# A change to a kernel

A Trainium2 kernel in raw Bass. Each change is traced through the code before it is run; then its result is given, and at the end why.

## The inputs

The reference program's inputs, by name, type and shape:

~~~text
x: float32 [4096, 256]
adj: int32 [4096, 4096]
L0_gnn_W: float32 [4, 256, 64]
L0_gnn_a: float32 [4, 128]
L0_gnn_b: float32 [4, 64]
L1_gnn_W: float32 [256, 256]
L1_gnn_b: float32 [256]
L1_gnn_a: float32 [256, 1]
L2_gnn_W: float32 [256, 256]
L2_gnn_a: float32 [512, 1]
L2_gnn_wtrans: float32 [512, 256]
L3_gnn_W: float32 [4, 256, 64]
L3_gnn_a: float32 [4, 128, 1]
~~~

## The kernel

This version passes the check below. Parts that the changes do not touch are left out, as marked.

~~~python
import concourse.bass as bass
from concourse import mybir
from contextlib import ExitStack
f32 = mybir.dt.float32
f32r = mybir.dt.float32r
bf16 = mybir.dt.bfloat16
fp16 = mybir.dt.float16
i32 = mybir.dt.int32
ALU = mybir.AluOpType
ACT = mybir.ActivationFunctionType
AXX = mybir.AxisListType.X
P = 128
N = 4096
D = 256
H = 4
O = D // H
T = N // P
B = 512
NB = N // B
TB = B // P
CH = 8
NC = T // CH
G = 4
E1 = D + 1
E2 = D + 2
EH = O + 1
QB, QZ = 3, 2
EZ = (QB + QZ) * EH
ZSCALE = 128.0
SC = D + 2 * H
EPS = 1e-5
BIG = 2.0 ** 125
def program(nc, x, adj, W0, a0, b0, W1, b1, a1, W2, a2, wtrans, W3, a3, out):
    RMAX = bass.bass_isa.ReduceOp.max
    ctx = ExitStack()
    with ctx:
        def tensors(scope):
            return lambda name, shape, dt: scope.enter_context(nc.sbuf_tensor(name, shape, dt))
        held = []
        def sem(name):
            held.append(nc.alloc_semaphore(name))
            return held[-1]
# ... lines 43 to 45 left out
                def _(pool):
                    nc.clear_and_free_semaphores(held)
            held.clear()
        def at(tile, i):
            return tile[(slice(None), bass.ds(i, 1)) + (slice(None),) * (len(tile.shape) - 2)].squeeze(1)
        def linker(eng, counter):
            count = [0]
            def link(ins, base=None):
                count[0] += 1
                ins.then_inc(counter, 1)
                eng.wait_ge(counter, count[0] if base is None else base + count[0])
            return link, count
        maskT = nc.dram_tensor("maskT_scratch", [NB, P, T * B], bf16, kind="Internal").ap()
        rows = nc.dram_tensor("rows_scratch", [H, N], f32, kind="Internal").ap()
        proj = nc.dram_tensor("proj_scratch", [2, P, 2 * SC], f32, kind="Internal").ap()
        sb = tensors(ctx)
        x_sb = sb("x_sb", [P, T, D], f32)
        identb = sb("identb", [P, P], bf16)
        zerob = sb("zerob", [P, P], bf16)
        mone = sb("mone", [P, TB], f32)
        sd = sb("sd", [P, T, 2 * H], f32)
# ... lines 67 to 71 left out
        colsum = sb("colsum", [P, 2, T], f32)
        acc = [ctx.enter_context(nc.psum_tensor(f"acc{i}", [P, 512], f32)) for i in range(4)]
        tp = [ctx.enter_context(nc.psum_tensor(f"tp{i}", [P, 512], f32)) for i in range(2)]
        fo = [ctx.enter_context(nc.psum_tensor(f"fo{i}", [P, 512], f32)) for i in range(2)]
        def setup():
# ... lines 77 to 81 left out
            with ExitStack() as scope, nc.Block() as block:
# ... lines 83 to 87 left out
                tmp = sb("tmp_s", [P, H, O], f32)
                ones = sb("ones_s", [P, P], f32)
                ident = sb("ident_s", [P, P], f32)
                @block.sync
                def _(sp):
                    for i, W in ((0, W0), (1, W3)):
                        for k in range(2):
                            sp.dma_start(wcat[i][:, k, 0:D].rearrange("p (h o) -> p h o", h=H),
                                         W[:, k * P:(k + 1) * P, :].rearrange("h p o -> p h o")).then_inc(w_loaded, 16)
                    sp.dma_start(w2s[:, :, :], W2.rearrange("(k p) o -> p k o", k=2)).then_inc(w_loaded, 16)
                    sp.dma_start(av[0][:, :, :], a0.partition_broadcast(P)).then_inc(w_loaded, 16)
                    sp.dma_start(av[1][:, :, :], a3.rearrange("h e z -> h (e z)").partition_broadcast(P)).then_inc(w_loaded, 16)
                    sp.dma_start(a2s[:, :], a2.rearrange("e z -> (e z)").partition_broadcast(P)).then_inc(w_loaded, 16)
                    sp.wait_ge(setup_done, 24)
                    for i in range(2):
                        sp.dma_start(proj[i], wcat[i][:, :, :].rearrange("p k c -> p (k c)")).then_inc(proj_stored, 16)
                    sp.wait_ge(proj_stored, 32)
                @block.scalar
                def _(act):
                    act.dma_start(x_sb[:, :, :], x.rearrange("(t p) d -> p t d", p=P)).then_inc(x_loaded, 16)
                    act.wait_ge(x_loaded, 16)
                @block.gpsimd
                def _(pool):
                    nc.gpsimd.memset(zerob[:, :], 0.0)
                    nc.gpsimd.memset(mone[:, :], -1.0)
                    nc.gpsimd.memset(ones[:, :], 1.0).then_inc(const_ready, 1)
                    pool.wait_ge(const_ready, 1)
                    nc.gpsimd.affine_select(out=ident[:, :], in_=ones[:, :], compare_op=ALU.is_equal, fill=0.0,
                                            base=0, pattern=[[-1, P]], channel_multiplier=1).then_inc(const_ready, 1)
                    pool.wait_ge(const_ready, 2)
                    nc.gpsimd.tensor_copy(identb[:, :], ident[:, :])
                @block.vector
                def _(dve):
                    link, _ = linker(dve, setup_done)
                    dve.wait_ge(w_loaded, 16 * 8)
                    for i in range(2):
                        for k in range(2):
                            for q in range(2):
                                link(nc.vector.tensor_tensor(tmp[:, :, :], wcat[i][:, k, 0:D].rearrange("p (h o) -> p h o", h=H),
                                                             av[i][:, :, q * O:(q + 1) * O], ALU.mult))
                                link(nc.vector.reduce_sum(wcat[i][:, k, D + H * q:D + H * (q + 1)], tmp[:, :, :], AXX))
                    tmp2 = tmp[:, :, :].rearrange("p h o -> p (h o)")
                    for k in range(2):
# ... lines 131 to 215 stand in the diff
            id_ready = sem(f"id_ready{l}")
            var_ready = sem(f"var_ready{l}")
            rstd_ready = sem(f"rstd_ready{l}")
            norm_ready = sem(f"norm_ready{l}")
            h_ready = sem(f"h_ready{l}")
            tr_done = sem(f"tr_done{l}")
            ht_ready = sem(f"ht_ready{l}")
            feat_done = sem(f"feat_done{l}")
            fo_free = sem(f"fo_free{l}")
            th_in = sem(f"th_in{l}")
            th_ready = sem(f"th_ready{l}")
            th_used = sem(f"th_used{l}")
            dots_used = sem(f"dots_used{l}")
# ... lines 229 to 234 stand in the diff
                hbuf = sb(f"hbuf{l}", [P, G, D], f32)
                hT = sb(f"hT{l}", [P, G, 2, P], f32)
                st6 = sb(f"st6_{l}", [P, T, 6], f32)
                mean = sb(f"mean{l}", [P, T], f32)
                gap = sb(f"gap{l}", [P, T], f32)
                vare = sb(f"vare{l}", [P, T], f32)
                rstd = sb(f"rstd{l}", [P, T], f32)
                nmr = sb(f"nmr{l}", [P, T], f32)
                bias = sb(f"bias{l}", [P, D], f32) if l < 2 else None
                a1_bc = sb("a1_bc", [P, D], f32) if l == 1 else None
                thin = sb("thin", [P, G, D], f32) if l == 1 else None
                th = sb("th", [P, G, D], f32) if l == 1 else None
                dots = sb("dots", [P, G, D], f32) if l == 1 else None
                junk = sb("dots_copy", [P, G, D], f32) if l == 1 else None
                NW = {0: 2, 1: 3, 2: 0, 3: 1}[l]
                @block.sync
                def _(sp):
# ... lines 252 to 260 stand in the diff
                    if l == 1:
                        nc.vector.memset(keep["F"][:, :, D:E1], 1.0)
                    elif l == 2:
                        for q, value in ((0, 1.0), (1, 0.0)):
                            nc.vector.memset(keep["X"][:, :, q, D:D + 1].bitcast(f32), value)
                            nc.vector.memset(keep["X"][:, :, q, D + 1:E2].bitcast(f32), 0.0)
                    else:
                        nc.vector.memset(keep["F"][:, :, :, O:EH], 1.0)
                    with dve.Fori(0, T) as t:
                        nc.vector.bn_stats(at(st6, t), at(x_sb, t)).then_inc(stat, 1)
                    dve.wait_ge(stat, T)
                    link, _ = linker(dve, chain)
                    link(nc.vector.tensor_tensor(gap[:, :], st6[:, :, 1], st6[:, :, 4], ALU.subtract))
                    link(nc.vector.scalar_tensor_tensor(out=vare[:, :], in0=gap[:, :], scalar=0.25, in1=gap[:, :],
                                                        op0=ALU.mult, op1=ALU.mult))
                    link(nc.vector.tensor_tensor(gap[:, :], st6[:, :, 2], st6[:, :, 5], ALU.add))
                    link(nc.vector.scalar_tensor_tensor(out=vare[:, :], in0=gap[:, :], scalar=1.0 / D, in1=vare[:, :],
                                                        op0=ALU.mult, op1=ALU.add))
                    link(nc.vector.tensor_tensor(mean[:, :], st6[:, :, 1], st6[:, :, 4], ALU.add))
                    nc.vector.tensor_scalar(vare[:, :], vare[:, :], EPS, None, ALU.add).then_inc(var_ready, 1)
                    dve.wait_ge(rstd_ready, 1)
                    nc.vector.scalar_tensor_tensor(out=nmr[:, :], in0=mean[:, :], scalar=-0.5, in1=rstd[:, :],
# ... lines 283 to 382 stand in the diff
            all_ready = sem(f"all_ready{l}")
            sub_ready = sem(f"sub_ready{l}")
            exp_ready = sem(f"exp_ready{l}")
            rr_ready = sem(f"rr_ready{l}")
            rt_done = sem(f"rt_done{l}")
            rT_ready = sem(f"rT_ready{l}")
            mh_ready = sem(f"mh_ready{l}")
            mean_done = sem(f"mean_done{l}")
            rows_stored = sem(f"rows_stored{l}")
            w_loaded = sem(f"wm_loaded{l}")
            bv_ready = sem(f"bv_ready{l}")
            zf_ready = sem(f"zf_ready{l}")
# ... lines 395 to 400 left out
            with ExitStack() as scope, nc.Block() as block:
                sb = tensors(scope)
                ident = sb(f"identm{l}", [P, P], f32)
                ones = sb(f"ones{l}", [P, P], f32)
                wr = sb(f"wm{l}", [P, 2, SC], f32)
# ... lines 406 to 412 left out
                if l != 2:
# ... lines 414 to 417 left out
                    Zh = Z[:, :, :, :].bitcast(fp16)
                @block.vector
                def _(dve):
                    link, count = linker(dve, chain)
                    nc.vector.tensor_copy(ident[:, :], identb[:, :])
                    nc.vector.memset(ones[:, :], 1.0)
                    if l == 2:
                        link(nc.vector.tensor_scalar(sd[:, :, 2:3], sd[:, :, 1:2], -1.0, None, ALU.mult))
                        nc.vector.reduce_max(red[:, 0:2], sd[:, :, 1:3].rearrange("p t h -> p h t"), AXX).then_inc(red_ready, 1)
                    else:
                        nc.vector.reduce_max(red[:, :], sd[:, :, H:2 * H].rearrange("p t h -> p h t"), AXX).then_inc(red_ready, 1)
                    link(nc.vector.reduce_sum(mh[:, :], colsum[:, :, :], AXX))
                    for k in range(2):
                        nc.vector.tensor_scalar(mhb[:, k, :], ones[:, :], mh[:, k:k + 1], 1.0 / N,
                                                ALU.mult, ALU.mult).then_inc(mh_ready, 1)
                    dve.wait_ge(all_ready, 1)
                    if l == 2:
                        nc.vector.tensor_tensor(dsh[:, :, 0:2], sd[:, :, 1:3],
                                                allred[:, 0:2].unsqueeze(1).to_broadcast([P, T, 2]), ALU.subtract).then_inc(sub_ready, 1)
# ... lines 437 to 439 left out
                    else:
                        nc.vector.tensor_tensor(dsh[:, :, :], sd[:, :, H:2 * H],
                                                allred[:, :].unsqueeze(1).to_broadcast([P, T, H]), ALU.subtract).then_inc(sub_ready, 1)
# ... lines 443 to 446 left out
                    nc.vector.tensor_copy(rT[0:NR, :], tp[0][0:NR, 0:P]).then_inc(rT_ready, 1)
                    if l != 2:
                        dve.wait_ge(exp_ready, 1)
                        nc.vector.tensor_tensor(bv[:, :, :], bco[:, :, :], vco[:, :, :], ALU.mult).then_inc(bv_ready, 1)
                        dve.wait_ge(bv_ready, 1)
                        nc.vector.tensor_scalar(vco[:, :, :], vco[:, :, :], ZSCALE, None, ALU.mult).then_inc(bv_ready, 1)
# ... lines 453 to 459 left out
                    else:
                        nc.vector.memset(meanbc[:, :, O:EH], 1.0)
                        nc.vector.tensor_copy(meanbc[:, :, 0:O], fo[0][:, 0:D].rearrange("p (h o) -> p h o", h=H))
                        dve.sem_inc(zf_free, G)
                        with dve.Fori(0, T // G) as t0:
                            for p in range(G):
# ... lines 466 to 469 left out
                                nc.vector.tensor_tensor(rest[:, p, :, :], bf[:, p, :, :], at(Z, t)[:, :, 0:EH],
                                                        ALU.subtract).then_inc(rest_ready, 1)
                            for p in range(G):
                                t = t0 * G + p
                                dve.wait_ge(second, t + 1)
                                nc.vector.tensor_tensor(at(Z, t)[:, :, 2 * EH:3 * EH], rest[:, p, :, :], at(Z, t)[:, :, EH:2 * EH],
                                                        ALU.subtract).then_inc(zf_free, 1)
                @block.gpsimd
                def _(pool):
                    pool.wait_ge(red_ready, 1)
                    nc.gpsimd.partition_all_reduce(allred[:, 0:n], red[:, 0:n], P, RMAX).then_inc(all_ready, 1)
                    if l != 2:
                        pool.wait_ge(bv_ready, 2)
                        with pool.Fori(0, T // G) as t0:
                            for p in range(G):
                                t = t0 * G + p
                                pool.wait_ge(zf_free, t + 1)
                                pool.sem_inc(bv_ready, 1)
                                nc.gpsimd.tensor_tensor(zf[:, p, :, :], at(F, t), at(vco, t).unsqueeze(2).to_broadcast([P, H, EH]), ALU.mult)
                                nc.gpsimd.tensor_tensor(bf[:, p, :, :], at(F, t), at(bv, t).unsqueeze(2).to_broadcast([P, H, EH]),
                                                        ALU.mult).then_inc(zf_ready, 1)
                @block.scalar
                def _(act):
                    act.wait_ge(sub_ready, 2)
                    if l == 2:
                        nc.scalar.activation(rr[:, 0:2, :], ssh[:, 0:2, :], ACT.Exp, scale=-0.8).then_inc(rr_ready, 1)
                        nc.scalar.activation(bco[:, :, 0:2], dsh[:, :, 0:2], ACT.Exp, scale=0.8)
                        nc.scalar.activation(vco[:, :, 0:2], dsh[:, :, 0:2], ACT.Exp, scale=0.2)
                    else:
                        nc.scalar.activation(rr[:, :, :], ssh[:, :, :], ACT.Exp, scale=-0.8).then_inc(rr_ready, 1)
                        nc.scalar.activation(bco[:, :, :], dsh[:, :, :], ACT.Exp, scale=0.8)
                        nc.scalar.activation(vco[:, :, :], dsh[:, :, :], ACT.Exp, scale=0.2).then_inc(exp_ready, 1)
                        with act.Fori(0, T // G) as t0:
                            for p in range(G):
                                t = t0 * G + p
                                act.wait_ge(zf_ready, t + 1)
                                nc.scalar.activation(at(Zh, t)[:, :, QB * EH:(QB + 1) * EH], zf[:, p, :, :], ACT.Copy).then_inc(first, 1)
                                nc.scalar.activation(at(Z, t)[:, :, 0:EH], bf[:, p, :, :], ACT.Copy).then_inc(first, 1)
                            for p in range(G):
                                t = t0 * G + p
                                act.wait_ge(rest_ready, t + 1)
                                nc.scalar.activation(at(Z, t)[:, :, EH:2 * EH], rest[:, p, :, :], ACT.Copy).then_inc(second, 1)
                @block.tensor
                def _(pe):
                    pe.wait_ge(mh_ready, 2)
                    if l != 2:
                        pe.wait_ge(w_loaded, 16)
                    for k in range(2):
                        if l == 2:
                            last = nc.tensor.matmul(fo[0][:, k * P:(k + 1) * P], mhb[:, k, :], ident[:, :], start=True, stop=True)
                        else:
                            last = nc.tensor.matmul(fo[0][:, 0:D], mhb[:, k, :], wr[:, k, 0:D], start=(k == 0), stop=(k == 1))
                    last.then_inc(mean_done, 1)
                    pe.wait_ge(rr_ready, 1)
                    nc.tensor.transpose(tp[0][0:NR, 0:P], rr[:, :, :].rearrange("p h t -> p (h t)")[:, 0:NR], ident[:, :]).then_inc(rt_done, 1)
                @block.sync
                def _(sp):
                    if l != 2:
                        sp.dma_start(wr[:, :, :].rearrange("p k c -> p (k c)"), proj[0 if l == 0 else 1]).then_inc(w_loaded, 16)
                    sp.wait_ge(rT_ready, 1)
                    sp.dma_start(rows.rearrange("h (t p) -> (h t) p", p=P)[0:NR, :], rT[0:NR, :]).then_inc(rows_stored, 16)
                    sp.wait_ge(rows_stored, 16)
        def gat(l, Z):
# ... lines 533 to 545 left out
            sp_step = sem(f"sp_step{l}")
            flag_turn = sem(f"flag_turn{l}")
            with ExitStack() as scope, nc.Block() as block:
                sb = tensors(scope)
                mask = sb(f"mask{l}", [P, T, B], bf16)
# ... lines 551 to 590 left out
                def _(act):
                    act.sem_inc(acc_free, TB)
                    def step(n, h, jp, slot):
                        act.wait_ge(used, n + 1)
                        for q in range(2):
                            last = nc.scalar.activation(cut[:, slot, 0, q, :], rbc[:, h % 2, :], ACT.Sigmoid,
                                                        bias=bco[:, bass.ds(jp * 2 + q, 1), h:h + 1].squeeze(1), scale=-BIG)
# ... lines 598 to 715 left out
                def _(dve):
                    nc.vector.reduce_max(red[:, :], e[:, 0, :], AXX).then_inc(red_ready, 1)
                    dve.wait_ge(all_ready, 1)
                    nc.vector.tensor_scalar(w[:, :], e[:, 0, :], allred[:, :], None, ALU.subtract).then_inc(sub_ready, 1)
                    dve.wait_ge(exp_ready, 1)
                    nc.vector.scalar_tensor_tensor(out=w[:, :], in0=e[:, 1, :], scalar=0.0, in1=w[:, :],
                                                   op0=ALU.not_equal, op1=ALU.mult).then_inc(w_ready, 1)
                    nc.vector.memset(Z1[:, :, :, E1:E2].bitcast(f32), 0.0)
                    with dve.Fori(0, T // G) as t0:
                        for p in range(G):
                            t = t0 * G + p
                            dve.wait_ge(hi_ready, t + 1)
                            nc.vector.scalar_tensor_tensor(out=Z1[:, bass.ds(t, 1), 1, 0:E1].squeeze(1), in0=at(F, t),
                                                           scalar=w[:, bass.ds(t, 1)],
                                                           in1=Z1[:, bass.ds(t, 1), 0, 0:E1].squeeze(1).bitcast(f32),
                                                           op0=ALU.mult, op1=ALU.subtract)
                @block.gpsimd
                def _(pool):
                    pool.wait_ge(red_ready, 1)
                    nc.gpsimd.partition_all_reduce(allred[:, :], red[:, :], P, RMAX).then_inc(all_ready, 1)
                @block.scalar
                def _(act):
                    act.wait_ge(sub_ready, 1)
                    nc.scalar.activation(w[:, :], w[:, :], ACT.Exp).then_inc(exp_ready, 1)
                    act.wait_ge(w_ready, 1)
                    with act.Fori(0, T // G) as t0:
                        for p in range(G):
                            t = t0 * G + p
                            nc.scalar.activation(Z1[:, bass.ds(t, 1), 0, 0:E1].squeeze(1), at(F, t), ACT.Copy,
                                                 scale=w[:, bass.ds(t, 1)]).then_inc(hi_ready, 1)
# ... lines 746 to 763 left out
                def _(sp):
                    def load_mask(b, c):
                        sp.dma_start(mask[:, c * CH:(c + 1) * CH, :], maskd[bass.ds(b, 1), :, c * CH:(c + 1) * CH, :].squeeze(0)
                                     ).then_inc(mask_loaded[c], 16)
                    for c in range(NC):
                        load_mask(0, c)
                    with sp.Fori(0, NB - 1) as b:
                        for c in range(NC):
                            sp.wait_ge(wide_ready, b * T + (c + 1) * CH)
                            sp.sem_inc(sp_step, 1)
                            load_mask(b + 1, c)
                @block.scalar
                def _(act):
                    with act.Fori(0, NB) as b:
                        for c in range(NC):
                            act.wait_ge(mask_loaded[c], 16 * b + 16)
                            act.sem_inc(act_step, 1)
                            with act.Fori(0, CH // R) as it:
                                for k in range(R):
                                    t = it * R + c * CH + k
                                    act.wait_ge(wide_used, b * T + t + 1)
                                    nc.scalar.activation(wide[:, k, :], at(mask, t), ACT.Copy).then_inc(wide_ready, 1)
# ... lines 786 to 840 left out
        def signed_attention(X):
# ... lines 842 to 863 left out
            with ExitStack() as scope, nc.Block() as block:
# ... lines 865 to 948 left out
                def _(act):
                    act.sem_inc(acc_free, TB)
                    def highs(u, s, t0, count):
                        with act.Fori(0, count // R) as it:
                            for k in range(R):
# ... lines 954 to 956 left out
                                nc.scalar.activation(Ghi[:, k, :], fac[:, k, :], ACT.Copy,
                                                     scale=vco[:, bass.ds(t, 1), s:s + 1].squeeze(1)).then_inc(hi_ready, 1)
# ... lines 959 to 991 left out
                def _(pe):
                    pe.sem_inc(used, R)
# ... lines 994 to 1001 left out
                    def products(u, t0, count):
                        with pe.Fori(0, count // R) as it:
                            for k in range(R):
                                t = it * R + t0 + k
                                for w, q in ((Ghi, 0), (Ghi, 1), (Glo, 0)):
# ... lines 1007 to 1010 left out
                                    for i in range(TB):
                                        last = nc.tensor.matmul(acc[i][:, 0:E2], w[:, k, i * P:(i + 1) * P],
                                                                X[:, bass.ds(t, 1), q, :].squeeze(1),
                                                                start=False, stop=False, skip_group_check=True)
                                last.then_inc(used, 1)
                    def closed():
                        for i in range(TB):
                            last = edge(i, False)
                        last.then_inc(acc_ready, 1)
                    def project(b):
                        pe.wait_ge(norm_ready, 2 * b + 2)
                        for i in range(TB + 1):
                            if i < TB:
                                for s in range(2):
                                    for k in range(2):
                                        last = nc.tensor.transpose(tp[i % 2][:, (s * 2 + k) * P:(s * 2 + k + 1) * P],
                                                                   e[:, s, i, k * P:(k + 1) * P], ident[:, :])
                                last.then_inc(turned, 1)
                            if i > 0:
                                pe.wait_ge(t_ready, b * TB + i)
                                p = (i - 1) % 2
                                for k in range(4):
                                    last = nc.tensor.matmul(fo[p][:, 0:D], eT[:, p, k, :], wt[:, k, :], start=(k == 0), stop=(k == 3))
                                last.then_inc(y_ready, 1)
# ... lines 1035 to 1050 left out
                def _(pool):
                    pool.sem_inc(elu_free, 2)
                    K = 5
                    def normalise(u, s):
# ... lines 1055 to 1057 left out
                        pool.sem_inc(flag_turn, 1)
# ... lines 1059 to 1062 left out
                        link(nc.gpsimd.tensor_tensor(es, es, fm[:, :, :], ALU.add), u * K)
                        link(nc.gpsimd.tensor_tensor(rc[:, :], es[:, :, D], mone[:, :], ALU.pow), u * K)
                        nc.gpsimd.tensor_tensor(es[:, :, 0:D], es[:, :, 0:D], rc[:, :].unsqueeze(2).to_broadcast([P, TB, D]),
                                                ALU.mult).then_inc(norm_ready, 1)
                        pool.wait_ge(norm_ready, u + 1)
                        pool.sem_inc(chain, 1)
                    def add(b):
                        for i in range(TB):
                            n = b * TB + i
                            pool.wait_ge(neg_ready, n + 1)
                            nc.gpsimd.tensor_tensor(neg[:, i % 2, :], neg[:, i % 2, :], mone[:, 0:1].to_broadcast([P, D]), ALU.add).then_inc(add_step, 1)
                            pool.wait_ge(add_step, 3 * n + 1)
                            nc.gpsimd.tensor_tensor(pos[:, i % 2, :], pos[:, i % 2, :], neg[:, i % 2, :], ALU.add).then_inc(add_step, 1)
                            pool.wait_ge(add_step, 3 * n + 2)
                            xs = x_sb[:, bass.ds(n, 1), :].squeeze(1)
                            nc.gpsimd.tensor_tensor(xs, xs, pos[:, i % 2, :], ALU.add).then_inc(add_step, 1)
                            pool.wait_ge(add_step, 3 * n + 3)
                            pool.sem_inc(elu_free, 1)
                    normalise(0, 0)
                    normalise(1, 1)
                    with pool.Fori(0, NB - 1) as b:
                        add(b)
                        normalise(b * 2 + 2, 0)
                        normalise(b * 2 + 3, 1)
                    add(NB - 1)
        def layer2():
            with ExitStack() as scope:
                X = tensors(scope)("X2", [P, T, 2, E2], f32r)
                features(2, None, 2, {"X": X})
                factors(2)
                signed_attention(X)
        def store_x():
            stored = sem("stored")
            with nc.Block() as block:
                @block.sync
                def _(sp):
                    sp.dma_start(out.rearrange("(t p) d -> p t d", p=P), x_sb[:, :, :]).then_inc(stored, 16)
                    sp.wait_ge(stored, 16)
        def gat_layer(l, bias):
            with ExitStack() as scope:
                Z = tensors(scope)(f"Z{l}", [P, T, H, EZ], bf16)
                with ExitStack() as inner:
                    F = tensors(inner)(f"F{l}", [P, T, H, EH], f32)
                    def load_w(sp, wr, b_, _, loaded):
# ... lines 1107 to 1117 stand in the diff
        clear_semaphores()
        layer2()
        clear_semaphores()
        gat_layer(3, None)
        store_x()
_INS = ["x", "adj", "L0_gnn_W", "L0_gnn_a", "L0_gnn_b", "L1_gnn_W", "L1_gnn_b", "L1_gnn_a",
        "L2_gnn_W", "L2_gnn_a", "L2_gnn_wtrans", "L3_gnn_W", "L3_gnn_a"]
def kernel(**inputs):
    import numpy as _np
    import concourse.bacc as _bacc
    from concourse import mybir as _mybir
    from concourse.bass_utils import run_bass_kernel_spmd as _run
# ... lines 1130 to 1135 left out
    args.append(nc.dram_tensor("out_x", (N, D), f32, kind="ExternalOutput").ap())
# ... lines 1137 to 1139 left out
~~~

## The check

Each version is built for the chip and then run in the instruction-level simulator with its race detector on. The run must end, and the outputs must be finite and agree with the reference within bounds. A version can fail by a data race, a semaphore race, a deadlock, NaN or inf, wrong values, a read of memory that it has not written, or a refusal by the build. The simulator fills memory that was never written with NaN and refuses most reads of bytes that still belong to an earlier tile.

## Change 1, to the kernel above

~~~diff
--- before.py
+++ after.py
@@ -131,85 +131,66 @@
                         for q in range(2):
                             link(nc.vector.tensor_tensor(tmp2, w2s[:, k, :], a2s[:, q * D:(q + 1) * D], ALU.mult))
                             link(nc.vector.reduce_sum(wa2[:, k, q:q + 1], tmp2, AXX))
-        def build_mask():
-            adj_loaded = [sem(f"adj_loaded{s}") for s in range(2)]
-            cast_done = sem("cast_done")
-            turned = sem("turned")
-            copied = sem("copied")
-            stored = [sem(f"mask_stored{s}") for s in range(2)]
-            half_free = sem("half_free")
-            sp_step = sem("sp_step_mask")
-            adj_t = adj.rearrange("(t p) j -> t p j", p=P)
-            slots = [tp[0], tp[1], fo[0], fo[1]]
-            with ExitStack() as scope, nc.Block() as block:
+        class MaskBuild:
+            def __init__(self, scope, stage):
                 sb = tensors(scope)
-                adj_sb = sb("adj_sb", [P, 2, N], i32)
-                adj16 = sb("adj16", [P, NC, CH * P], bf16)
-                stage = sb("stage", [P, 2, T, B], bf16)
-                def row_tiles(eng, body, after=None):
-                    with eng.Fori(0, NB // 2) as pair:
-                        for s in range(2):
-                            b = pair * 2 + s
-                            for it in range(TB):
-                                body(b * TB + it, b, s, it)
-                            if after:
-                                after(b, s)
-                @block.sync
-                def _(sp):
-                    def load(t, b, s, it):
-                        sp.wait_ge(cast_done, NC * t + NC)
-                        sp.sem_inc(sp_step, 1)
-                        sp.dma_start(adj_sb[:, it % 2, :], adj_t[bass.ds(t, 1)].squeeze(0)).then_inc(adj_loaded[it % 2], 16)
-                    row_tiles(sp, load)
-                @block.scalar
-                def _(act):
-                    act.sem_inc(cast_done, 2 * NC)
-                    def cast(t, b, s, it):
-                        act.wait_ge(adj_loaded[it % 2], 8 * (b * TB + it - it % 2) + 16)
-                        for c in range(NC):
-                            act.wait_ge(turned, t * NC + c + 1)
-                            nc.scalar.activation(adj16[:, c, :], adj_sb[:, it % 2, c * CH * P:(c + 1) * CH * P],
-                                                 ACT.Relu).then_inc(cast_done, 1)
-                    row_tiles(act, cast)
-                @block.tensor
-                def _(pe):
-                    pe.sem_inc(turned, NC)
-                    def turn(t, b, s, it):
-                        for c in range(NC):
-                            pe.wait_ge(cast_done, t * NC + c + 1 + 2 * NC)
-                            pe.wait_ge(copied, t * NC + c + 1)
-                            for q in range(CH):
-                                last = nc.tensor.transpose(slots[c][:, :].bitcast(bf16)[:, q * P:(q + 1) * P],
-                                                           adj16[:, c, q * P:(q + 1) * P], identb[:, :])
-                            last.then_inc(turned, 1)
-                    row_tiles(pe, turn)
-                @block.vector
-                def _(dve):
-                    dve.sem_inc(copied, NC)
-                    def copy(t, b, s, it):
-                        if it == 0:
-                            dve.wait_ge(half_free, b + 1)
-                        for c in range(NC):
-                            dve.wait_ge(turned, t * NC + c + 1 + NC)
-                            nc.vector.tensor_scalar(stage[:, s, c * CH:(c + 1) * CH, it * P:(it + 1) * P],
-                                                    slots[c][:, :].bitcast(bf16).rearrange("p (q i) -> p q i", q=CH),
-                                                    0.0, None, ALU.is_gt).then_inc(copied, 1)
-                    row_tiles(dve, copy)
-                @block.gpsimd
-                def _(pool):
-                    pool.sem_inc(half_free, 2)
-                    with pool.Fori(0, NB // 2) as pair:
-                        for s in range(2):
-                            b = pair * 2 + s
-                            pool.wait_ge(copied, (b * TB + TB) * NC + NC)
-                            pool.sem_inc(sp_step, 1)
-                            pool.dma_start(maskT[bass.ds(b, 1)].squeeze(0), stage[:, s, :, :].rearrange("p t i -> p (t i)")
-                                           ).then_inc(stored[s], 16)
-                            pool.wait_ge(stored[s], 16 * pair + 16)
-                            pool.sem_inc(half_free, 1)
-        def features(l, load_w, n, keep):
-            tps = [tp[0], tp[1], acc[0], acc[1]]
-            fos = [fo[0], fo[1], acc[2], acc[3]]
+                self.stage = stage
+                self.adj_sb = sb("adj_sb", [P, 2, N], i32)
+                self.adj16 = sb("adj16", [P, NC, CH * P], bf16)
+                self.slots = [tp[0], tp[1]]
+                self.adj_loaded = [sem(f"adj_loaded{s}") for s in range(2)]
+                self.cast_done = sem("cast_done")
+                self.turned = sem("turned")
+                self.copied = sem("copied")
+                self.half_free = sem("half_free")
+                self.stored = [sem(f"mask_stored{s}") for s in range(2)]
+                self.sp_step = sem("sp_step_mask")
+            def load(self, sp):
+                adj_t = adj.rearrange("(t p) j -> t p j", p=P)
+                with sp.Fori(0, T // 2) as pair:
+                    for p in range(2):
+                        t = pair * 2 + p
+                        sp.wait_ge(self.cast_done, NC * t + NC)
+                        sp.sem_inc(self.sp_step, 1)
+                        sp.dma_start(self.adj_sb[:, p, :], adj_t[bass.ds(t, 1)].squeeze(0)).then_inc(self.adj_loaded[p], 16)
+            def cast(self, act, b, s):
+                for it in range(TB):
+                    t = b * TB + it
+                    act.wait_ge(self.adj_loaded[it % 2], 8 * (t - it % 2) + 16)
+                    for c in range(NC):
+                        act.wait_ge(self.turned, t * NC + c + 1)
+                        nc.scalar.activation(self.adj16[:, c, :], self.adj_sb[:, it % 2, c * CH * P:(c + 1) * CH * P],
+                                             ACT.Relu).then_inc(self.cast_done, 1)
+            def turn(self, pe, b, s):
+                for it in range(TB):
+                    t = b * TB + it
+                    for c in range(NC):
+                        pe.wait_ge(self.cast_done, t * NC + c + 1 + 2 * NC)
+                        pe.wait_ge(self.copied, t * NC + c + 1)
+                        for q in range(CH):
+                            last = nc.tensor.transpose(self.slots[c % 2][:, :].bitcast(bf16)[:, q * P:(q + 1) * P],
+                                                       self.adj16[:, c, q * P:(q + 1) * P], identb[:, :])
+                        last.then_inc(self.turned, 1)
+            def copy(self, dve, b, s):
+                for it in range(TB):
+                    t = b * TB + it
+                    if it == 0:
+                        dve.wait_ge(self.half_free, b + 1)
+                    for c in range(NC):
+                        dve.wait_ge(self.turned, t * NC + c + 1 + NC)
+                        nc.vector.tensor_scalar(self.stage[:, s, c * CH:(c + 1) * CH, it * P:(it + 1) * P],
+                                                self.slots[c % 2][:, :].bitcast(bf16).rearrange("p (q i) -> p q i", q=CH),
+                                                0.0, None, ALU.is_gt).then_inc(self.copied, 1)
+            def store(self, pool, b, s):
+                pool.wait_ge(self.copied, (b * TB + TB) * NC + 2)
+                pool.sem_inc(self.sp_step, 1)
+                pool.dma_start(maskT[bass.ds(b, 1)].squeeze(0), self.stage[:, s, :, :].rearrange("p t i -> p (t i)")
+                               ).then_inc(self.stored[s], 16)
+                pool.wait_ge(self.stored[s], 8 * (b - s) + 16)
+                pool.sem_inc(self.half_free, 1)
+        def features(l, load_w, n, keep, stage=None):
+            tps = [fo[p // 2][:, p % 2 * D:(p % 2 + 1) * D] for p in range(G)]
+            fos = acc
             stat = sem(f"stat{l}")
             chain = sem(f"norm_chain{l}")
             w_loaded = sem(f"wr_loaded{l}")
@@ -229,6 +210,7 @@
             x_biased = sem(f"x_biased{l}")
             with ExitStack() as scope, nc.Block() as block:
                 sb = tensors(scope)
+                mask = MaskBuild(scope, stage) if stage is not None else None
                 wr = sb(f"wr{l}", [P, 2, n], f32) if l != 2 else wa2
                 ident = sb(f"ident{l}", [P, P], f32)
                 mhalf = sb(f"mhalf{l}", [P, T], f32)
@@ -252,9 +234,13 @@
                     if NW:
                         load_w(sp, wr, bias, a1_bc, w_loaded)
                         sp.wait_ge(w_loaded, 16 * NW)
+                    if mask:
+                        mask.load(sp)
                 @block.vector
                 def _(dve):
                     dve.sem_inc(fo_free, G)
+                    if mask:
+                        dve.sem_inc(mask.copied, 2)
                     if l == 1:
                         dve.sem_inc(th_used, G)
                     nc.vector.tensor_copy(ident[:, :], identb[:, :]).then_inc(id_ready, 1)
@@ -283,100 +269,122 @@
                                                    op0=ALU.mult, op1=ALU.mult).then_inc(norm_ready, 1)
                     if NW:
                         dve.wait_ge(w_loaded, 16 * NW)
-                    with dve.Fori(0, T // G) as t0:
-                        for p in range(G):
-                            t = t0 * G + p
-                            dve.wait_ge(feat_done, t + G + 1)
-                            if l == 1:
-                                dve.wait_ge(th_used, t + 1)
-                                nc.vector.tensor_tensor(thin[:, p, :], fos[p][:, 0:D], bias[:, :], ALU.add).then_inc(th_in, 1)
-                                nc.vector.tensor_copy(at(keep["F"], t)[:, 0:D], fos[p][:, 0:D]).then_inc(fo_free, 1)
-                            elif l == 2:
-                                hi = keep["X"][:, bass.ds(t, 1), 0, 0:D].squeeze(1)
-                                nc.vector.tensor_copy(hi, hbuf[:, p, :]).then_inc(th_in, 1)
-                                nc.vector.tensor_copy(at(sd, t)[:, 0:2], fos[p][:, 0:2])
-                                dve.wait_ge(th_in, t + 1)
-                                nc.vector.tensor_tensor(keep["X"][:, bass.ds(t, 1), 1, 0:D].squeeze(1), hbuf[:, p, :],
-                                                        hi.bitcast(f32), ALU.subtract).then_inc(fo_free, 1)
-                            else:
-                                nc.vector.tensor_copy(at(keep["F"], t)[:, :, 0:O], fos[p][:, 0:D].rearrange("p (h o) -> p h o", h=H))
-                                nc.vector.tensor_copy(at(sd, t), fos[p][:, D:SC]).then_inc(fo_free, 1)
-                        if l == 1:
+                    with dve.Fori(0, T // G // 2) as pair:
+                        for s in range(2):
+                            t0 = pair * 2 + s
                             for p in range(G):
                                 t = t0 * G + p
-                                dve.wait_ge(th_ready, t + 1)
-                                dve.wait_ge(dots_used, t + 1)
-                                nc.vector.tensor_tensor(dots[:, p, :], th[:, p, :], a1_bc[:, :], ALU.mult).then_inc(th_used, 1)
+                                dve.wait_ge(feat_done, t + G + 1)
+                                if l == 1:
+                                    dve.wait_ge(th_used, t + 1)
+                                    nc.vector.tensor_tensor(thin[:, p, :], fos[p][:, 0:D], bias[:, :], ALU.add).then_inc(th_in, 1)
+                                    nc.vector.tensor_copy(at(keep["F"], t)[:, 0:D], fos[p][:, 0:D]).then_inc(fo_free, 1)
+                                elif l == 2:
+                                    hi = keep["X"][:, bass.ds(t, 1), 0, 0:D].squeeze(1)
+                                    nc.vector.tensor_copy(hi, hbuf[:, p, :]).then_inc(th_in, 1)
+                                    nc.vector.tensor_copy(at(sd, t)[:, 0:2], fos[p][:, 0:2])
+                                    dve.wait_ge(th_in, t + 1)
+                                    nc.vector.tensor_tensor(keep["X"][:, bass.ds(t, 1), 1, 0:D].squeeze(1), hbuf[:, p, :],
+                                                            hi.bitcast(f32), ALU.subtract).then_inc(fo_free, 1)
+                                else:
+                                    nc.vector.tensor_copy(at(keep["F"], t)[:, :, 0:O], fos[p][:, 0:D].rearrange("p (h o) -> p h o", h=H))
+                                    nc.vector.tensor_copy(at(sd, t), fos[p][:, D:SC]).then_inc(fo_free, 1)
+                            if l == 1:
+                                for p in range(G):
+                                    t = t0 * G + p
+                                    dve.wait_ge(th_ready, t + 1)
+                                    dve.wait_ge(dots_used, t + 1)
+                                    nc.vector.tensor_tensor(dots[:, p, :], th[:, p, :], a1_bc[:, :], ALU.mult).then_inc(th_used, 1)
+                            if mask:
+                                mask.copy(dve, t0, s)
                 @block.gpsimd
                 def _(pool):
                     nc.gpsimd.memset(mhalf[:, :], -0.5).then_inc(x_biased, 1)
                     pool.wait_ge(x_biased, 1)
                     pool.wait_ge(var_ready, 1)
                     nc.gpsimd.tensor_tensor(rstd[:, :], vare[:, :], mhalf[:, :], ALU.pow).then_inc(rstd_ready, 1)
-                    if l == 0:
+                    if mask:
+                        pool.sem_inc(mask.half_free, 2)
                         pool.wait_ge(w_loaded, 16 * NW)
-                        with pool.Fori(0, T) as t:
-                            pool.wait_ge(h_ready, t + 1)
-                            pool.sem_inc(x_biased, 1)
-                            nc.gpsimd.tensor_tensor(at(x_sb, t), at(x_sb, t), bias[:, :], ALU.add)
+                        with pool.Fori(0, T // G // 2) as pair:
+                            for s in range(2):
+                                t0 = pair * 2 + s
+                                for p in range(G):
+                                    t = t0 * G + p
+                                    pool.wait_ge(h_ready, t + 1)
+                                    pool.sem_inc(x_biased, 1)
+                                    nc.gpsimd.tensor_tensor(at(x_sb, t), at(x_sb, t), bias[:, :], ALU.add)
+                                mask.store(pool, t0, s)
                 @block.scalar
                 def _(act):
                     act.sem_inc(ht_ready, G)
+                    if mask:
+                        act.sem_inc(mask.cast_done, 2 * NC)
                     if l == 1:
                         act.sem_inc(dots_used, G)
                     act.wait_ge(norm_ready, 1)
-                    with act.Fori(0, T // G) as t0:
-                        for p in range(G):
-                            t = t0 * G + p
-                            act.wait_ge(tr_done, t + 1)
-                            if l == 2:
-                                act.wait_ge(fo_free, t + 1)
-                            nc.scalar.activation(hbuf[:, p, :], at(x_sb, t), ACT.Relu, bias=nmr[:, bass.ds(t, 1)],
-                                                 scale=rstd[:, bass.ds(t, 1)]).then_inc(h_ready, 1)
-                        for p in range(G):
-                            t = t0 * G + p
-                            act.wait_ge(tr_done, t + G + 1)
-                            act.wait_ge(feat_done, t + 1)
-                            for k in range(2):
-                                last = nc.scalar.activation(hT[:, p, k, :], tps[p][:, k * P:(k + 1) * P], ACT.Copy,
-                                                            accum_out=colsum[:, k, bass.ds(t, 1)])
-                            last.then_inc(ht_ready, 1)
-                        if l == 1:
+                    with act.Fori(0, T // G // 2) as pair:
+                        for s in range(2):
+                            t0 = pair * 2 + s
                             for p in range(G):
                                 t = t0 * G + p
-                                act.wait_ge(th_in, t + 1)
-                                act.wait_ge(th_used, t + 1)
-                                nc.scalar.activation(th[:, p, :], thin[:, p, :], ACT.Tanh,
-                                                     accum_out=keep["e"][:, 1, bass.ds(t, 1)]).then_inc(th_ready, 1)
+                                act.wait_ge(tr_done, t + 1)
+                                if l == 2:
+                                    act.wait_ge(fo_free, t + 1)
+                                nc.scalar.activation(hbuf[:, p, :], at(x_sb, t), ACT.Relu, bias=nmr[:, bass.ds(t, 1)],
+                                                     scale=rstd[:, bass.ds(t, 1)]).then_inc(h_ready, 1)
                             for p in range(G):
                                 t = t0 * G + p
-                                act.wait_ge(th_used, t + G + 1)
-                                nc.scalar.activation(junk[:, p, :], dots[:, p, :], ACT.Copy,
-                                                     accum_out=keep["e"][:, 0, bass.ds(t, 1)]).then_inc(dots_used, 1)
+                                act.wait_ge(tr_done, t0 * G + (p | 1) + G + 1)
+                                act.wait_ge(feat_done, t + 1)
+                                for k in range(2):
+                                    last = nc.scalar.activation(hT[:, p, k, :], tps[p][:, k * P:(k + 1) * P], ACT.Copy,
+                                                                accum_out=colsum[:, k, bass.ds(t, 1)])
+                                last.then_inc(ht_ready, 1)
+                            if l == 1:
+                                for p in range(G):
+                                    t = t0 * G + p
+                                    act.wait_ge(th_in, t + 1)
+                                    act.wait_ge(th_used, t + 1)
+                                    nc.scalar.activation(th[:, p, :], thin[:, p, :], ACT.Tanh,
+                                                         accum_out=keep["e"][:, 1, bass.ds(t, 1)]).then_inc(th_ready, 1)
+                                for p in range(G):
+                                    t = t0 * G + p
+                                    act.wait_ge(th_used, t + G + 1)
+                                    nc.scalar.activation(junk[:, p, :], dots[:, p, :], ACT.Copy,
+                                                         accum_out=keep["e"][:, 0, bass.ds(t, 1)]).then_inc(dots_used, 1)
+                            if mask:
+                                mask.cast(act, t0, s)
                 @block.tensor
                 def _(pe):
                     pe.sem_inc(tr_done, G)
+                    if mask:
+                        pe.sem_inc(mask.turned, NC)
                     pe.sem_inc(feat_done, G)
                     pe.wait_ge(id_ready, 1)
                     if NW:
                         pe.wait_ge(w_loaded, 16 * NW)
-                    with pe.Fori(0, T // G) as t0:
-                        for p in range(G):
-                            t = t0 * G + p
-                            pe.wait_ge(h_ready, t + 1)
-                            pe.wait_ge(ht_ready, t + 1)
-                            for k in range(2):
-                                last = nc.tensor.transpose(tps[p][:, k * P:(k + 1) * P],
-                                                           hbuf[:, p, k * P:(k + 1) * P], ident[:, :])
-                            last.then_inc(tr_done, 1)
-                        for p in range(G):
-                            t = t0 * G + p
-                            pe.wait_ge(ht_ready, t + G + 1)
-                            pe.wait_ge(fo_free, t + 1)
-                            for k in range(2):
-                                last = nc.tensor.matmul(fos[p][:, 0:n], hT[:, p, k, :], wr[:, k, 0:n],
-                                                        start=(k == 0), stop=(k == 1))
-                            last.then_inc(feat_done, 1)
+                    with pe.Fori(0, T // G // 2) as pair:
+                        for s in range(2):
+                            t0 = pair * 2 + s
+                            for p in range(G):
+                                t = t0 * G + p
+                                pe.wait_ge(h_ready, t + 1)
+                                pe.wait_ge(ht_ready, t0 * G + (p | 1) + 1)
+                                for k in range(2):
+                                    last = nc.tensor.transpose(tps[p][:, k * P:(k + 1) * P],
+                                                               hbuf[:, p, k * P:(k + 1) * P], ident[:, :])
+                                last.then_inc(tr_done, 1)
+                            for p in range(G):
+                                t = t0 * G + p
+                                pe.wait_ge(ht_ready, t + G + 1)
+                                pe.wait_ge(fo_free, t + 1)
+                                for k in range(2):
+                                    last = nc.tensor.matmul(fos[p][:, 0:n], hT[:, p, k, :], wr[:, k, 0:n],
+                                                            start=(k == 0), stop=(k == 1))
+                                last.then_inc(feat_done, 1)
+                            if mask:
+                                mask.turn(pe, t0, s)
         def factors(l, F=None, Z=None):
             chain = sem(f"chain{l}")
             red_ready = sem(f"red_ready{l}")
@@ -1107,11 +1115,11 @@
                         sp.dma_start(wr[:, :, :].rearrange("p k c -> p (k c)"), proj[0 if l == 0 else 1]).then_inc(loaded, 16)
                         if bias is not None:
                             sp.dma_start(b_[:, :], bias.rearrange("h o -> (h o)").partition_broadcast(P)).then_inc(loaded, 16)
-                    features(l, load_w, SC, {"F": F})
+                    stage = Z[:, :, :, :].rearrange("p t h e -> p (t h e)")[:, 0:2 * T * B].rearrange("p (s t i) -> p s t i", s=2, t=T)
+                    features(l, load_w, SC, {"F": F}, stage if l == 0 else None)
                     factors(l, F, Z)
                 gat(l, Z)
         setup()
-        build_mask()
         gat_layer(0, b0)
         clear_semaphores()
         layer1()
~~~

### Trace

1. The diff in order.
 - `build_mask` becomes class `MaskBuild`: `adj_sb`, `adj16`, nine semaphores, `slots` cut from four banks to `tp[0]`, `tp[1]`; `stage` is passed in.
 - `features`: `tps` become halves of `fo[0]`, `fo[1]`; `fos` become `acc[0..3]`.
 - sync: `mask.load`. vector: `sem_inc(mask.copied, 2)`, paired loop, `mask.copy`.
 - gpsimd: `half_free` preset, paired loop, `mask.store`. scalar: `cast_done` preset, `tr_done` threshold with `p | 1`, `mask.cast`. tensor: `turned` preset, `ht_ready` threshold with `p | 1`, `mask.turn`.
 - `gat_layer`: `stage` is a view of `Z`, only for `l == 0`; the `build_mask()` call goes.

2. Loop counts. T = 32, G = 4, TB = 4, NB = 8, NC = 4. `T // G // 2` is 4 pairs, so `t0` runs 0..7 and equals both the feature group and the mask block b. `b * TB + it` covers 0..31, and `load` covers the same 32 tiles.

3. Does the `stage` view fit in `Z`? EH = 65 and EZ = 5 * 65 = 325, so a row has 32 * 4 * 325 = 41600 bf16 elements. The slice takes 2 * 32 * 512 = 32768 of them. `Z` is opened in `gat_layer` before `features`, and its printed writers and readers are in `factors` and `gat`, whose blocks come later. The features phase writes `keep["F"]`, another tensor. The pool waits `stored[s]` for every store, so no DMA still reads `stage` when its stream ends.

4. SBUF bytes per partition at layer 0's features. x_sb 32768, identb and zerob 512, mone 16, sd 1024, colsum 256: 34576. Z 83200 and F 33280: 151056. adj_sb 2 * 4096 * 4 = 32768 and adj16 8192: 192016. wr 2112, ident 512, mhalf 128: 194768. hbuf 4096, hT 4096, st6 768: 203728. Five [P, 32] vectors 640 and bias 1024: 205392. The Trainium skill gives about 208 KiB usable, leaving about 7400. Lines 67 to 71 are left out; the persistent names visible elsewhere, such as `bco` and `vco` at 512 each, are small. The total cannot be completed, but nothing printed exceeds the limit.

5. Loads and casts. `cast_done` starts at 8. `load` t = 0 needs 4, t = 1 needs 8, t = 2 needs 12, which is tile 0's four casts, freeing slot 0. Last, t = 31 needs 128 = 8 + 120, tiles 0..29. `cast` waits `8 * (t - it % 2) + 16`: t = 0 gives 16, t = 2 gives 32 on slot 0, t = 3 gives 32 on slot 1, t = 31 gives 256 = 16 * 16. Each wait asks for all DMAs issued on that slot so far, and the next is held back by the casts. `adj16[c]`: t = 1, c = 0 needs `turned` 5, the preset 4 plus chunk 0.

6. Are two mask banks enough with `copied` preset to 2? Let n = 4t + c; slot is c % 2 = n % 2 since NC is even. `turn` waits `copied` >= n + 1, hence n - 1 copies finished, chunks 0..n-2. Chunk n - 2 is exactly the previous user of that bank. `copy` waits `turned` >= n + 5, the preset 4 plus n + 1 chunks. Eight bf16 transposes fill 8 * 256 = 2048 bytes, one bank. PE and VectorE never hold the same `tp` bank together.

7. Store. For b = 0 the wait is 16 + 2 = 18, preset 2 plus 16 copies; for b = 7 it is 128 + 2 = 130, all copies. `stored[s]` wants 8 * (b - s) + 16: 16 for b = 0 and 1, 32 for b = 2, 64 for b = 7, one DMA at a time per slot. `half_free` starts at 2; `copy` at b = 2 wants 3, so store 0 has landed before slot 0 is overwritten.

8. Shared transpose banks: can PE write `fo[0]`'s second half while ScalarE reads its first? The Trainium skill states that different engines collide on a bank and quadrant even at disjoint columns. ScalarE's read at t0 = 0, p = 0 wants `tr_done` 0 + 1 + 4 + 1 = 6, preset 4 plus transposes 0 and 1. At t0 = 1, p = 0, PE's write wants `ht_ready` 4 + 1 + 1 = 6, preset 4 plus copies 0 and 1 of group 0. For p = 2 or 3 the pair is closed with `p | 1` = 3: at t0 = 7, reading wants 28 + 3 + 5 = 36, all 32 transposes. Both directions cover both tenants.

9. Does the `p | 1` wait create a cycle inside a group? ScalarE issues all four `hbuf` activations before any copy, and PE's four transposes depend only on those and on the previous group's copies. Copy 0 waiting for transpose 1 is therefore met.

10. Feature outputs. `acc[p]` gets one accumulation group per bank, `start=(k == 0)`, 264 columns at most. PE waits `fo_free` t + 1 with preset 4, thus the previous group's evacuation; VectorE waits `feat_done` t + 5 with preset 4. `hT[p]` is rewritten only after `feat_done` t + 1, and `hbuf[p]` after `tr_done` t + 1 (layer 2 adds `fo_free`). The Trainium skill says matmuls complete in program order, so an increment on the last of each group covers its predecessors.

11. Interleaving across engines. Each compute engine runs group t0, then mask block t0. Could VectorE's `copy` starve PE? `copy` at block t0 waits `turned`, supplied by `turn` t0, which waits casts t0 and earlier copies. ScalarE's `cast` follows its copies for t0 and needs only the load and earlier turns. PE reaches `turn` after matmuls whose `fo_free` comes from VectorE's previous group. `half_free` comes from the store two blocks back, and the pool's bias adds need only `h_ready`, with nobody waiting on the pool's adds in this block. Every edge points to earlier work.

12. Removed waits and readers. The old block's end ordered `maskT` before everything; its printed loader is the sync `load_mask` in a later block, and the pool's final `stored` wait precedes that block. `identb`, read by `turn`, is written in `setup`. The `if mask:` branch that replaces `l == 0` is true only when `stage` is given, and `bias` exists there. `mone`, `colsum` and `sd` keep their writers. Layers 1 to 3 pass no stage, so no mask call runs.

13. Operand rules. GpSimd touches SBUF, plus a DMA; ScalarE's cast writes SBUF; VectorE's `copy` takes a single PSUM input and writes bf16 to SBUF; narrow PSUM writes are PE transposes into contiguous aligned pairs. These are legal.

14. Weighing. The riskiest new access is the half-bank sharing in `fo[0]` and `fo[1]`, closed by `ht_ready, t0 * G + (p | 1) + 1` and `tr_done, t0 * G + (p | 1) + G + 1`. Next is SBUF room, with about 7400 bytes for unseen tensors. No printed line breaks an order or value, so the forecast is that the version passes, with remaining doubt on space.

Verdict before the run: it passes the check (chance of passing: 86 in 100).

### Result

The version passed the check.

## Why change 1 passed

A near version failed with a data race:

~~~text
PsumBankConflict: PSUM bank conflict (core 0): Activation READ(fo0) and the earlier PE WRITE(fo0) both use PSUM bank 6, partitions 0-31, and nothing orders them: the earlier instruction is PE instruction #4 and engine Activation is only synchronized with PE instructions through #2.
Prior Instruction I-1114 :  PE Matmult out=[dt.float32@fo0_set+384:[[512, 128], [1, 128]]] in=[dt.float32@ident0_set:[[128, 128], [1, 128]], dt.float32@hbuf0_set+384:[[1024, 128], [1, 128]]] start_tensor_calc=True stop_tensor_calc=True is_transpose=True tile_size=(128, 128) tile_position=(0, 0)  update:S[tr_done0]++1
[cut]
~~~

From that version to this one:

~~~diff
--- before.py
+++ after.py
@@ -336,5 +336,5 @@
                             for p in range(G):
                                 t = t0 * G + p
-                                act.wait_ge(tr_done, t + G + 1)
+                                act.wait_ge(tr_done, t0 * G + (p | 1) + G + 1)
                                 act.wait_ge(feat_done, t + 1)
                                 for k in range(2):
@@ -371,5 +371,5 @@
                                 t = t0 * G + p
                                 pe.wait_ge(h_ready, t + 1)
-                                pe.wait_ge(ht_ready, t + 1)
+                                pe.wait_ge(ht_ready, t0 * G + (p | 1) + 1)
                                 for k in range(2):
                                     last = nc.tensor.transpose(tps[p][:, k * P:(k + 1) * P],
~~~

The change places two transpose outputs in each of `fo[0]` and `fo[1]`: `tps[p]` is half `p % 2` of `fo[p // 2]`. The PSUM page gives the deciding rule: two engines may not access one bank and quadrant at once, even at disjoint columns. So each engine must wait for both tenants of the bank.

In the near version ScalarE's copy for p = 0 waited `tr_done` t + G + 1, which at t = 0 is 5: the preset 4 plus one group's increment. The transposes of p = 1 could then still be writing the same bank. The message shows this: a PE transpose writing `fo0_set+384`, the second 128 columns of p = 1's half, reading `hbuf0_set+384`, unordered with an Activation read of `fo0`; ScalarE was synchronized with PE only through #2, the prior write being #4.

`act.wait_ge(tr_done, t0 * G + (p | 1) + G + 1)` raises that to 6, both transpose groups. The second differing line, `pe.wait_ge(ht_ready, t0 * G + (p | 1) + 1)`, guards the opposite direction: at t0 = 1, p = 0 it asks for 6, the preset 4 plus the copies for p = 0 and p = 1 of group 0, so both tenants of `fo[0]` have been read before PE rewrites the bank. The near message does not show that direction; a version lacking only this line is not run.

On a chip. No chip run of this version is shown, and a pass in the simulator leaves that open.

The trace in hindsight. The forecast was right. Step 8 decided it: both waits cover both tenants of the shared bank, 6 and 6 for the first pair, 36 for the last transposes. Step 5's phrase "Each wait asks for all DMAs issued on that slot so far" holds too: at a cast's wait the next load on its slot, that of tile t + 2, is still held, since it needs `cast_done` 4t + 12, the preset 8 plus the casts of tiles 0 to t. Step 4 rested on left-out lines 67 to 71; the pass settles its space doubt for the build.

To carry over. When a change packs two tiles into one PSUM bank, check that each engine's wait, in both directions, covers every tile in that bank and not only the one it touches.
